# A change to a kernel

A Trainium2 kernel in raw Bass. Each change is traced through the code before it is run; then its result is given, and at the end why.

## The inputs

From the reference program:

~~~python
kernel_name = 'mk_xattn_seq_d4_seqx_r8_91b437'
~~~

The reference program's inputs, by name, type and shape:

~~~text
x: float32 [32, 64, 128]
ctx_1024: float32 [32, 64, 128]
mask_SxS2_ik0: int32 [64, 64]
mask_Bx1x1xS2_if1: int32 [32, 1, 1, 64]
mask_Bx1xSxS2_ff0: float32 [32, 1, 64, 64]
L0_xattn_Wq: float32 [128, 128]
L0_xattn_bq: float32 [128]
L0_xattn_Wk: float32 [128, 128]
L0_xattn_bk: float32 [128]
L0_xattn_Wv: float32 [128, 128]
L0_xattn_bv: float32 [128]
L0_xattn_Wo: float32 [128, 128]
L0_xattn_bo: float32 [128]
L0_xattn_ln_gamma: float32 [128]
L0_xattn_ln_beta: float32 [128]
L1_xattn_self_wq: float32 [128, 128]
L1_xattn_self_bq: float32 [128]
L1_xattn_self_wk: float32 [128, 128]
L1_xattn_self_bk: float32 [128]
L1_xattn_self_wv: float32 [128, 128]
L1_xattn_self_bv: float32 [128]
L1_xattn_self_wo: float32 [128, 128]
L1_xattn_self_bo: float32 [128]
L1_xattn_cross_wq: float32 [128, 128]
L1_xattn_cross_bq: float32 [128]
L1_xattn_cross_wk: float32 [128, 128]
L1_xattn_cross_bk: float32 [128]
L1_xattn_cross_wv: float32 [128, 128]
L1_xattn_cross_bv: float32 [128]
L1_xattn_cross_wo: float32 [128, 128]
L1_xattn_cross_bo: float32 [128]
L1_xattn_ff_w1: float32 [128, 512]
L1_xattn_ff_b1: float32 [512]
L1_xattn_ff_w2: float32 [512, 128]
L1_xattn_ff_b2: float32 [128]
L1_xattn_n1_g: float32 [128]
L1_xattn_n1_b: float32 [128]
L1_xattn_n2_g: float32 [128]
L1_xattn_n2_b: float32 [128]
L1_xattn_n3_g: float32 [128]
L1_xattn_n3_b: float32 [128]
L2_xattn_Wt: float32 [128, 128]
L2_xattn_bt: float32 [128]
L2_xattn_Wv: float32 [128, 128]
L2_xattn_bv: float32 [128]
L2_xattn_Wg: float32 [128, 256]
L2_xattn_bg: float32 [128]
L2_xattn_gamma: float32 [128]
L2_xattn_beta: float32 [128]
L3_xattn_ln1_w: float32 [128]
L3_xattn_ln2_w: float32 [128]
L3_xattn_Wq: float32 [128, 1024]
L3_xattn_Wk: float32 [128, 256]
L3_xattn_Wv: float32 [128, 256]
L3_xattn_Wo: float32 [1024, 128]
L3_xattn_Wgate: float32 [128, 512]
L3_xattn_Wup: float32 [128, 512]
L3_xattn_Wdown: float32 [512, 128]
~~~

## The kernel

This version passes the check below. Parts that the changes do not touch are left out, as marked.

~~~python
from contextlib import ExitStack
import numpy as np
import concourse.bass as bass
from concourse import mybir
F32 = mybir.dt.float32
BF16 = mybir.dt.bfloat16
I32 = mybir.dt.int32
ALU = mybir.AluOpType
ACT = mybir.ActivationFunctionType
AX = mybir.AxisListType
B, S, D = 32, 64, 128
H, DH = 16, 8
GB = 4
GT = GB * S
NG = B // GB
NT = B * S // 128
TG = GT // 128
NPH = 3
NP = H // 2
FF = 512
FT = FF // 128
NKV, HD3 = 4, 64
NQ3 = H // 2
MASKED = -float(2 ** 60)
LN_EPS, RMS_EPS, Q_EPS = 1e-5, 1e-6, 1e-5
SC8 = float(DH) ** -0.5
CV = {n: i for i, n in enumerate(
    ["g0", "b0"] + [f"{k}{p}" for p in range(NPH) for k in ("bq", "bk", "bv")] + [f"b1_{i}" for i in range(FT)]
    + ["bt", "bvis", "bg", "ln1", "ln2"])}
RV = {n: i for i, n in enumerate(["bo0", "bo1", "bo2", "b2", "g1", "be1", "g2", "be2", "g3", "be3", "g4", "be4"])}
C_ID, C_E2, C_E1, C_H2, C_PAIR, C_ROPEQ, C_COS, C_SIN, C_END = 0, 128, 256, 384, 386, 394, 522, 586, 650
NK3 = NKV * HD3
S_BANK, PT_BANK, PV_BANK, A_BANK, B_BANK = (0, 1, 2), (3, 4), 5, 6, 7
S3_BANK, PT3_BANK, RING = (0, 1), 3, (6, 7, 4, 2)
def constants():
# ... lines 36 to 48 left out
    cos, sin = np.cos(ang).T.astype(np.float32), np.sin(ang).T.astype(np.float32)
    sin = np.concatenate([-sin[:HD3 // 2], sin[HD3 // 2:]], 0)
    c[:, C_ROPEQ:C_ROPEQ + 2 * S] = np.tile(np.concatenate([cos, sin], 1), (2, 1)) * np.float32(HD3 ** -0.5)
# ... lines 52 to 54 left out
def build(nc, dr, out):
    with ExitStack() as ctx:
        def sb(name, shape, dt=F32):
            return ctx.enter_context(nc.sbuf_tensor(name, shape, dt))
        def sem(name):
            return ctx.enter_context(nc.semaphore(name))
        x_all = sb("x_all", [128, NT, D])
        wide = sb("wide", [128, 2 * GB * H * S])
        q3 = wide[:, 0:4096].rearrange("p (a b m q) -> p a b m q", a=2, b=GB, m=NQ3)
        k3 = wide[:, 4096:6144].rearrange("p (a b n k) -> p a b n k", a=2, b=GB, n=NKV)
        qc = wide[:, 6144:7168].rearrange("p (a c b q) -> p a c b q", a=2, c=2, b=GB)
        xn_all = wide[:, 0:NT * D].rearrange("p (n d) -> p n d", d=D)
        ctx_t = wide[:, 2048:4096]
        r_op = wide[:, 4096:8192].rearrange("p (a b n k) -> p a b n k", a=2, b=GB, n=NP)
        blocks = sb("blocks", [128, 3584])
        v3 = blocks[:, 0:2048].rearrange("p (a b n d) -> p a b n d", a=2, b=GB, n=2)
        v_bd = blocks[:, 0:2048].rearrange("p (a b d) -> p a b d", a=2, b=GB * NP)
        l_op = blocks[:, 2048:3072].rearrange("p (a b n q) -> p a b n q", a=2, b=GB, n=2)
        k_t = blocks[:, 3072:3584].rearrange("p (a k) -> p a k", a=2)
        late = sb("late", [128, 2 * 8 * GT])
# ... lines 75 to 78 left out
        cst = sb("cst", [128, C_END])
        cv = sb("cv", [128, len(CV)])
        rv = sb("rv", [128, len(RV), D])
        idb = sb("idb", [128, 3, 128], BF16)
        ones = sb("ones", [128, 128])
        wa = sb("wa", [128, NPH, 4, 128])
        w1 = sb("w1", [128, FF])
        w2 = sb("w2", [128, FT, D])
        wl2 = sb("wl2", [128, 4, D])
        wq3 = sb("wq3", [128, H, 128])
        wk3 = sb("wk3", [128, NK3])
        wv3 = sb("wv3", [128, NKV * HD3])
        wo3 = sb("wo3", [128, 8, D])
        wg3 = sb("wg3", [128, 2, FF])
        wd3 = sb("wd3", [128, FT, D])
        mself = sb("mself", [128, S], I32)
        bself = sb("bself", [128, S], BF16)
        bcross = sb("bcross", [128, B * S], BF16)
        m3a = sb("m3a", [128, B, S], BF16)
# ... lines 98 to 165 left out
        ps = ctx.enter_context(nc.psum_tensor("ps", [128, 8, 512], F32))
        ident = cst[:, C_ID:C_ID + 128]
        A, Bk, PV = ps[:, A_BANK, :], ps[:, B_BANK, :], ps[:, PV_BANK, :]
        def col(name):
            i = CV[name]
            return cv[:, i:i + 1]
        def row(name, n=TG):
            return rv[:, RV[name], :].unsqueeze(1).to_broadcast([128, n, D])
        names = """ld_x0 ld_x ld_small ld_rv ld_w0 ld_wa ld_ctx0 ld_ctx ld_w ld_m ld_w3 cst_bf quant q_sum q_abs q_gam q_gc ones_set vz pz
            ln0_mv ln0_ve ln0_r ln0 m_bias m3_split
            pe_in act_in pe_qk dve_l dve_k dve_r pe_v dve_v pe_s dve_max pe_sm act_exp pe_pt act_pt pe_pv act_ot
            pe_ot dve_rc dve_atok pe_at act_at pe_o pool_res dve_y dve_st dve_mv dve_ve pool_r dve_yn pool_yg pool_x
            f_in f_ine f_h f_g f_o f_y f_st f_mv f_ve f_r f_yn f_yg f_x f_res
            v_sum v_mean v_pe v_evac v_half g_max g_max2 g_exp g_er g_sc g_gp g_sig g_w g_f
            g_st g_mv g_ve g_r g_yn g_yg g_x
            h_sq h_ms h_r h_n p_use d_use a_use d_kr d_q s3 s3m s3x s3e s3s s3r s3n t3 t3e pv3 pv3e
            m_sq m_ms m_r m_n m_th st_out""".split()
        sm = {n: sem(n) for n in names}
        block = ctx.enter_context(nc.Block())
        STEPS = (
            (("l_in", 3), ("md", -3), ("in", 1), ("l_text", 3), ("q0", 1), ("l_back", 2), ("q1", 1)),
            (("k", 1), ("q2", 1), ("q3", 1), ("l_gate", 3), ("q4", 1), ("m_in", -2)),
            (("mg0", -2), ("mu0", -2), ("q5", 1), ("kt", 1), ("q6", 1)),
            (("q7", 1), ("mg1", -2), ("mu1", -2), ("v", 1), ("out", -1)),
        )
        ROUNDS = range(-3, NG + 3)
        EARLY = {2: ((-3, 0),), 3: ((-3, 1),), 4: ((-3, 2),), 5: ((-3, 3),), 6: ((-2, 0),), 7: ((-2, 1),), 8: ((-2, 2), (-2, 3))}
        NEARLY = 7
        BY_ACT = ("in", "l_in", "l_text", "l_gate", "l_back", "kt", "v", "m_in")
        def step(r, u):
            return [(what, r + d) for what, d in STEPS[u] if 0 <= r + d < NG]
        order = [use for r in ROUNDS for u in range(GB) for use in step(r, u)]
        slot = {use: n for n, use in enumerate(order)}
        def filled(what, g):
            return slot[what, g] + 1
        def ring_bank(n):
            return (4, 7)[n % 2] if n < NEARLY else RING[n % len(RING)]
        def before(n):
            return max((m for m in range(n) if ring_bank(m) == ring_bank(n)), default=None)
        def bank_of(what, g):
            return ps[:, ring_bank(slot[what, g]), :]
        def released(what, g):
            mine = what in BY_ACT
            return (sm["a_use" if mine else "d_use"],
                    sum((w in BY_ACT) == mine for w, _ in order[:slot[what, g] + 1]))
        NW = NPH * NG
        NS = NPH * B
        def v_slot(u, c, h2):
            return (u % 2) * 16 + (u // 2) * 8 + 2 * c + h2
        @block.sync
        def _(eng):
            x_v = dr["x_tok"].rearrange("(n p) d -> p n d", p=128)
            wa_v = wa[:, :, :, :].rearrange("p a b c -> p (a b c)")
            eng.dma_start(wa_v[:, 0:4 * 128], dr["wa"][:, 0:4 * 128]).then_inc(sm["ld_w0"], 16)
            eng.dma_start(x_all[:, 0:TG, :], x_v[:, 0:TG, :]).then_inc(sm["ld_x0"], 16)
            eng.dma_start(ctx_t[:, 0:GT], dr["ctx_t"][:, 0:GT]).then_inc(sm["ld_ctx0"], 16)
            eng.dma_start(x_all[:, TG:NT, :], x_v[:, TG:NT, :]).then_inc(sm["ld_x"], 16)
            eng.dma_start(ctx_t[:, GT:], dr["ctx_t"][:, GT:]).then_inc(sm["ld_ctx"], 16)
            eng.dma_start(wa_v[:, 4 * 128:], dr["wa"][:, 4 * 128:]).then_inc(sm["ld_wa"], 16)
            eng.dma_start(mself[0:S, :], dr["mask_self"]).then_inc(sm["ld_m"], 16)
            eng.dma_start(mself[S:128, :], dr["mask_self"]).then_inc(sm["ld_m"], 16)
            eng.dma_start(mcross[:, :], dr["mask_cross"].partition_broadcast(128)).then_inc(sm["ld_m"], 16)
            eng.dma_start(w1[:, :], dr["w1"]).then_inc(sm["ld_w"], 16)
            eng.dma_start(w2[:, :, :], dr["w2"].rearrange("(t p) n -> p t n", p=128)).then_inc(sm["ld_w"], 16)
            eng.dma_start(wl2[:, :, :].rearrange("p a b -> p (a b)"), dr["wl2"]).then_inc(sm["ld_w"], 16)
            m3_src = dr["mask_l3"].rearrange("b q k -> q b k")
            for half in range(2):
                eng.dma_start(m3[half * S:(half + 1) * S, :, :], m3_src).then_inc(sm["ld_w3"], 16)
            eng.dma_start(ctx_tok[:, :, :], dr["ctx_tok"].rearrange("(n p) d -> p n d", p=128)).then_inc(sm["ld_w3"], 16)
            for t, n in ((wq3[:, :, :].rearrange("p a b -> p (a b)"), "wq3"),
                         (wk3[:, :], "wk3"),
                         (wv3[:, :], "wv3"), (wo3[:, :, :].rearrange("p a b -> p (a b)"), "wo3"),
                         (wg3[:, :, :].rearrange("p a b -> p (a b)"), "wg3"),
                         (wd3[:, :, :].rearrange("p a b -> p (a b)"), "wd3")):
                eng.dma_start(t, dr[n]).then_inc(sm["ld_w3"], 16)
            o_v = out.rearrange("(n p) d -> p n d", p=128)
            for g in range(NG):
                eng.wait_ge(*released("md", g))
                eng.dma_start(o_v[:, TG * g:TG * g + TG, :], x_all[:, TG * g:TG * g + TG, :])\
                   .then_inc(sm["st_out"], 16)
            eng.wait_ge(sm["st_out"], 16 * NG)
        LD_W3 = 16 * 9
        @block.tensor
        def _(pe):
            mm = nc.tensor.matmul
            pe.wait_ge(sm["ones_set"], 1)
            pe.wait_ge(sm["q_abs"], 1)
            mm(PV[:, 0:4], ones[:, :], qs[:, :], start=True, stop=True).then_inc(sm["q_sum"], 1)
            pe.wait_ge(sm["ld_small"], 32)
# ... lines 255 to 269 left out
            def kv_src(w):
                ph, g = divmod(w, NG)
                return in_t[:, w % 2, :] if ph == 1 else ctx_t[:, g * GT:g * GT + GT]
            def project_qk(w):
                ph = w // NG
                pe.wait_ge(sm["act_in"], w + 1)
                if w == 0:
                    pe.wait_ge(sm["quant"], 1)
                    pe.wait_ge(sm["ld_ctx0"], 16)
                elif w == 1:
                    pe.wait_ge(sm["ld_ctx"], 16)
                elif w == NG:
                    pe.wait_ge(sm["ld_wa"], 16)
                mm(A[:, 0:GT], wa[:, ph, 0, :], in_t[:, w % 2, :], start=True, stop=True)
                mm(A[:, GT:2 * GT], wa[:, ph, 1, :], kv_src(w), start=True, stop=True).then_inc(sm["pe_qk"], 1)
            def project_v(w):
                ph = w // NG
                pe.wait_ge(sm["dve_k"], w + 1)
                for t in range(TG):
                    ins = mm(A[:, t * 128:t * 128 + 128], kv_src(w)[:, t * 128:t * 128 + 128], wa[:, ph, 2, :],
                             start=True, stop=True)
                ins.then_inc(sm["pe_v"], 1)
# ... lines 292 to 313 left out
            def subtract_max(t):
                pe.wait_ge(sm["dve_max"], t + 1)
                mm(ps[:, S_BANK[t % 3], :], idb[:, 0, :], negm[:, t % 4, :].unsqueeze(2).to_broadcast([128, NP, S]),
                   start=False, stop=True, skip_group_check=True).then_inc(sm["pe_sm"], 1)
            def transpose_probs(t):
                pe.wait_ge(sm["act_exp"], t + 1)
                if t >= 2:
                    pe.wait_ge(sm["act_pt"], t - 1)
                for c in range(4):
                    ins = nc.tensor.transpose(ps[:, PT_BANK[t % 2], c * 128:c * 128 + 128],
                                              probs[:, t % 2, c * 128:c * 128 + 128], ident)
                ins.then_inc(sm["pe_pt"], 1)
# ... lines 326 to 339 left out
            def out_tokens(w):
                pe.wait_ge(sm["act_ot"], GB * (w + 1))
                if w >= 1:
                    pe.wait_ge(sm["dve_y"], w)
                for t in range(TG):
                    for h2 in range(2):
                        n = 2 * t + h2
                        ins = nc.tensor.transpose(Bk[:, n * 128:n * 128 + 128],
                                                  o_t[:, w % 2, t, h2, :], ident)
                ins.then_inc(sm["pe_ot"], 1)
            def out_features(w):
                pe.wait_ge(sm["dve_atok"], w + 1)
                for t in range(TG):
                    ins = nc.tensor.transpose(Bk[:, t * 128:t * 128 + 128], a_tok[:, w % 2, t, :], ident)
                ins.then_inc(sm["pe_at"], 1)
            def project_out(w):
                pe.wait_ge(sm["act_at"], w + 1)
                for t in range(TG):
                    ins = mm(Bk[:, t * 128:t * 128 + 128], a_t[:, w % 2, t * 128:t * 128 + 128], wa[:, w // NG, 3, :],
                             start=True, stop=True)
                ins.then_inc(sm["pe_o"], 1)
# ... lines 361 to 387 left out
            def mlp_in(g):
                pe.wait_ge(sm["pool_x"], NG + g + 1)
                for t in range(TG):
                    ins = nc.tensor.transpose(ps[:, PT_BANK[0], t * 128:t * 128 + 128], x_all[:, TG * g + t, :], ident)
                ins.then_inc(sm["f_in"], 1)
            def mlp_up(g):
                pe.wait_ge(sm["f_ine"], g + 1)
                if g >= 2:
                    pe.wait_ge(sm["f_g"], 2 * g - 2)
                for i in range(FT):
                    bank = ((0, 1), (2, 5))[g % 2][i // 2]
                    ins = mm(ps[:, bank, (i % 2) * GT:(i % 2) * GT + GT], w1[:, i * 128:i * 128 + 128], in_t[:, g % 2, :],
                             start=True, stop=True, skip_group_check=True)
                    if i % 2:
                        ins.then_inc(sm["f_h"], 1)
            def mlp_down(g):
                pe.wait_ge(sm["f_g"], 2 * g + 2)
                if g >= 1:
                    pe.wait_ge(sm["f_y"], g)
                for t in range(TG):
                    for i in range(FT):
                        ins = mm(ps[:, A_BANK, t * 128:t * 128 + 128], h_t[:, g % 2, i, t * 128:t * 128 + 128],
                                 w2[:, i, :], start=(i == 0), stop=(i == FT - 1), skip_group_check=True)
                ins.then_inc(sm["f_o"], 1)
# ... lines 412 to 431 left out
            def part_q(g, i):
                if i == 0:
                    pe.wait_ge(*released("in", g))
                for j in range(2):
                    ins = mm(bank_of(f"q{i}", g)[:, j * GT:j * GT + GT], wq3[:, 2 * i + j, :], hn_t[:, g % 2, 0:GT],
                             start=True, stop=True, skip_group_check=True)
                return ins
            def part_kv(what, g):
                for i in range(TG):
                    ins = mm(bank_of(what, g)[:, i * NK3:i * NK3 + NK3], hn_t[:, g % 2, GT + i * 128:GT + i * 128 + 128],
                             (wk3 if what == "k" else wv3)[:, :], start=True, stop=True, skip_group_check=True)
                return ins
            def part_out(g):
                pe.wait_ge(sm["pv3e"], GB * (g + 1))
                for t in range(TG):
                    for i in range(8):
                        ins = mm(bank_of("out", g)[:, t * 128:t * 128 + 128], a3_t[:, g % 2, i, t * 128:t * 128 + 128],
                                 wo3[:, i, :], start=(i == 0), stop=(i == 7), skip_group_check=True)
                return ins
            def part_text(g):
                pe.wait_ge(*released("l_in", g))
                return mm(bank_of("l_text", g)[:, 0:GT], wl2[:, 0, :], xl_t[:, g % 2, :], start=True, stop=True)
            def part_gate(g):
                pe.wait_ge(*released("l_text", g))
                bank = bank_of("l_gate", g)
                for b in range(GB):
                    n = g * GB + b
                    mm(bank[:, GT + b * S:GT + b * S + S], vp[:, n:n + 1].to_broadcast([128, 128]),
                       tp_t[:, g % 2, b * S:b * S + S], start=True, stop=True, skip_group_check=True)
                return mm(bank[:, 0:GT], wl2[:, 2, :], tp_t[:, g % 2, :], start=True, stop=True, skip_group_check=True)
            def part_gate_up(g, j, i):
                if (j, i) == (0, 0):
                    pe.wait_ge(*released("m_in", g))
                for c in range(2):
                    f = 2 * i + c
                    ins = mm(bank_of(("mg", "mu")[j] + str(i), g)[:, c * GT:c * GT + GT], wg3[:, j, f * 128:f * 128 + 128],
                             hm_t[:, g % 2, :], start=True, stop=True, skip_group_check=True)
                return ins
            def part_down(g):
                pe.wait_ge(*released("mu1", g))
                for t in range(TG):
                    for i in range(FT):
                        ins = mm(bank_of("md", g)[:, t * 128:t * 128 + 128], h3[:, i, t * 128:t * 128 + 128], wd3[:, i, :],
                                 start=(i == 0), stop=(i == FT - 1), skip_group_check=True)
                return ins
            def fill(what, g):
                n = slot[what, g]
                if before(n) is not None:
                    pe.wait_ge(*released(*order[before(n)]))
                elif n == 1:
                    pe.wait_ge(sm["dve_y"], NW)
# ... lines 483 to 497 left out
                    ins = part_down(g)
                else:
                    ins = part_gate_up(g, "gu".index(what[1]), int(what[2]))
                ins.then_inc(sm["p_use"], 1)
            def scores3(t):
                g, u = divmod(t, GB)
                gs = g % 2
                bank = ps[:, S3_BANK[t % 2], :]
                if u == 0:
                    pe.wait_ge(sm["d_q"], NQ3 * (g + 1))
                    pe.wait_ge(*released("kt", g))
                if t >= 2:
                    pe.wait_ge(sm["s3x"], t - 1)
                mm(bank, idb[:, 1, :], m3a[:, t, :].unsqueeze(1).to_broadcast([128, NP, S]),
                   start=True, stop=False, skip_group_check=True)
                mm(bank, idb[:, 2, :], m3b[:, t, :].unsqueeze(1).to_broadcast([128, NP, S]),
                   start=False, stop=False, skip_group_check=True)
                for a in range(2):
                    for m in range(4):
                        h, c = (m % 2) * S, (2 * a + m // 2) * 128
                        ins = mm(bank[h:h + S, c:c + 128], q3[:, gs, u, 4 * a + m, :],
                                 k3[:, gs, u, 2 * a:2 * a + 2, :], start=False, stop=True, skip_group_check=True)
                ins.then_inc(sm["s3"], 1)
            def transpose3(t):
                pe.wait_ge(sm["s3n"], t + 1)
                if t >= 1:
                    pe.wait_ge(sm["t3e"], t)
                for c in range(4):
                    ins = nc.tensor.transpose(ps[:, PT3_BANK, c * 128:c * 128 + 128],
                                              probs[:, t % 2, c * 128:c * 128 + 128], ident)
                ins.then_inc(sm["t3"], 1)
            def values3(t):
                g, u = divmod(t, GB)
                pe.wait_ge(sm["t3e"], t + 1)
                if u == 0:
                    pe.wait_ge(*released("v", g))
                if t >= 1:
                    pe.wait_ge(sm["pv3e"], t)
                for a in range(2):
                    ins = mm(PV[:, a * 256:a * 256 + 256], v3[:, g % 2, u, a, :],
                             probs_t[:, t % 2, a * 256:a * 256 + 256], start=True, stop=True, skip_group_check=True)
                ins.then_inc(sm["pv3"], 1)
            def batch_step(r, u):
                t = GB * r + u
# ... lines 542 to 576 left out
        def _(act):
            A_ = nc.scalar.activation
# ... lines 579 to 584 left out
            def evac_in(w):
                ph = w // NG
                act.wait_ge(sm["pe_in"], w + 1)
                if ph == 0:
                    ins = A_(in_t[:, w % 2, :], A[:, 0:GT], ACT.Identity, bias=col("b0"), scale=col("g0"))
                else:
                    ins = A_(in_t[:, w % 2, :], A[:, 0:GT], ACT.Copy)
                ins.then_inc(sm["act_in"], 1)
            def exps(t):
                act.wait_ge(sm["pe_sm"], t + 1)
                A_(probs[:, t % 2, :], ps[:, S_BANK[t % 3], :], ACT.Exp, scale=SC8).then_inc(sm["act_exp"], 1)
            def evac_pt(t):
                act.wait_ge(sm["pe_pt"], t + 1)
                A_(probs_t[:, t % 2, :], ps[:, PT_BANK[t % 2], :], ACT.Copy).then_inc(sm["act_pt"], 1)
            def evac_ot(t):
                w, u = divmod(t, GB)
                act.wait_ge(sm["pe_pv"], t + 1)
                c = (u % 2) * S
                A_(o_t[:, w % 2, u // 2, :, c:c + S], PV[:, u * 128:u * 128 + 128].rearrange("p (h q) -> p h q", h=2),
                   ACT.Copy).then_inc(sm["act_ot"], 1)
            def evac_at(w):
                act.wait_ge(sm["pe_at"], w + 1)
                A_(a_t[:, w % 2, :], Bk[:, 0:GT], ACT.Identity, bias=col(f"bv{w // NG}")).then_inc(sm["act_at"], 1)
# ... lines 608 to 621 left out
            def f_in(g):
                act.wait_ge(sm["f_in"], g + 1)
                A_(in_t[:, g % 2, :], ps[:, PT_BANK[0], 0:GT], ACT.Copy).then_inc(sm["f_ine"], 1)
            def l2_exp(g):
                gs = g % 2
                act.wait_ge(sm["g_max2"], g + 1)
                act.wait_ge(*released("l_gate", g))
                if g >= 2:
                    act.wait_ge(sm["g_f"], g - 1)
                for b in range(GB):
                    ins = A_(ex[:, gs, b, :], agp[:, gs, GT + b * S:GT + b * S + S], ACT.Exp, bias=agm2[:, gs, b:b + 1],
                             scale=2.0, accum_out=exs[:, gs, b:b + 1])
                ins.then_inc(sm["g_exp"], 1)
            def l2_tanh(g):
                act.wait_ge(sm["g_gp"], g + 1)
                if g >= 2:
                    act.wait_ge(sm["g_w"], g - 1)
                A_(gate[:, g % 2, :], gp[:, g % 2, :], ACT.Tanh, bias=bgh[:, :], scale=0.5).then_inc(sm["g_sig"], 1)
            def sq3(g):
                if g >= 2:
                    act.wait_ge(sm["h_n"], g - 1)
                act.wait_ge(sm["g_x"], g + 1)
                for i in range(4):
                    src = x_all[:, TG * g + i, :] if i < 2 else ctx_tok[:, TG * g + i - 2, :]
                    n = 4 * g + i
                    if n >= 2:
                        act.wait_ge(sm["h_sq"], n - 1)
                    A_(sq[:, i % 2, :], src, ACT.Square, accum_out=ss3[:, g % 2, i:i + 1]).then_inc(sm["h_sq"], 1)
            def m_sq(g):
                act.wait_ge(*released("out", g))
                if g >= 2:
                    act.wait_ge(sm["m_n"], g - 1)
                for i in range(TG):
                    n = TG * g + i
                    if n >= 2:
                        act.wait_ge(sm["m_sq"], n - 1)
                    A_(sqm[:, i % 2, :], x_all[:, n, :], ACT.Square, accum_out=ssm[:, g % 2, i:i + 1]).then_inc(sm["m_sq"], 1)
            def rms(g):
                gs = g % 2
                act.wait_ge(sm["h_r"], g + 1)
                if g >= 2:
                    act.wait_ge(sm["p_use"], filled("in", g - 2))
                for i in range(4):
                    src = x_all[:, TG * g + i, :] if i < 2 else ctx_tok[:, TG * g + i - 2, :]
                    ins = A_(hn[:, gs, i, :], src, ACT.Copy, scale=rs3[:, gs, i:i + 1])
                ins.then_inc(sm["h_n"], 1)
            def m_rms(g):
                act.wait_ge(sm["m_r"], g + 1)
                if g >= 2:
                    act.wait_ge(sm["p_use"], filled("m_in", g - 2))
                for i in range(TG):
                    ins = A_(hm[:, g % 2, i, :], x_all[:, TG * g + i, :], ACT.Copy, scale=rsm[:, g % 2, i:i + 1])
                ins.then_inc(sm["m_n"], 1)
            def read(what, g):
                bank = bank_of(what, g)
                gs = g % 2
                act.wait_ge(sm["p_use"], filled(what, g))
                if what == "in":
                    ins = A_(hn_t[:, gs, :], bank, ACT.Copy, scale=col("ln1"))
                elif what == "m_in":
                    ins = A_(hm_t[:, gs, :], bank[:, 0:GT], ACT.Copy, scale=col("ln2"))
                elif what == "l_in":
                    if g >= 2:
                        act.wait_ge(sm["g_f"], g - 1)
                    ins = A_(xl_t[:, gs, :], bank[:, 0:GT], ACT.Copy)
                elif what == "l_text":
                    ins = A_(tp_t[:, gs, :], bank[:, 0:GT], ACT.Identity, bias=col("bt"))
                elif what == "l_gate":
                    if g >= 2:
                        act.wait_ge(sm["g_gp"], g - 1)
                    ins = A_(agp[:, gs, :], bank, ACT.Copy)
                elif what == "l_back":
                    if g >= 2:
                        act.wait_ge(sm["g_yn"], g - 1)
                    ins = A_(fused[:, gs, :], bank[:, 0:GT], ACT.Copy)
                elif what == "kt":
                    for j in range(2):
                        ins = A_(k3[j * S:j * S + S, gs, :, j::2, :].rearrange("p b a k -> p a b k"),
                                 bank[j * S:j * S + S, :].rearrange("p (a b k) -> p a b k", b=GB, k=S), ACT.Copy)
                else:
                    src = bank.rearrange("p (t a j d) -> p j t a d", t=TG, a=2, j=2)
                    dst = v3[:, gs, :, :, :].rearrange("p (t i) a (j d) -> p i j t a d", i=2, j=2)
                    for j in range(2):
                        for i in range(2):
                            ins = A_(dst[j * S:j * S + S, i, j], src[i * S:i * S + S, j], ACT.Copy)
                ins.then_inc(sm["a_use"], 1)
            def m_tanh(g, i):
                act.wait_ge(sm["p_use"], filled(f"mg{i}", g))
                A_(th[i], bank_of(f"mg{i}", g), ACT.Tanh, scale=0.5).then_inc(sm["m_th"], 1)
            def exps3(t):
                act.wait_ge(sm["s3x"], t + 1)
                A_(p3[:, t % 3, :], p3[:, t % 3, :], ACT.Exp).then_inc(sm["s3e"], 1)
            def evac_t3(t):
                act.wait_ge(sm["t3"], t + 1)
                A_(probs_t[:, t % 2, :], ps[:, PT3_BANK, :], ACT.Copy).then_inc(sm["t3e"], 1)
            def evac_pv3(t):
                g, u = divmod(t, GB)
                act.wait_ge(sm["pv3"], t + 1)
                if g >= 2 and u == 0:
                    act.wait_ge(sm["p_use"], filled("out", g - 2))
                A_(a3_t[:, g % 2, :, u * S:u * S + S], PV.rearrange("p (a q) -> p a q", q=S), ACT.Copy)\
                    .then_inc(sm["pv3e"], 1)
# ... lines 724 to 779 left out
        def _(dve):
            V = nc.vector
# ... lines 782 to 806 left out
            def ln0(g):
                dve.wait_ge(sm["ld_x" if g else "ld_x0"], 16)
                if g >= 2:
                    dve.wait_ge(sm["ln0"], g - 1)
                for t in range(TG):
                    V.bn_stats(st[:, g % 2, t, :], x_all[:, TG * g + t, :]).then_inc(sm["ln0_mv"], 1)
                for t in range(TG):
                    dve.wait_ge(sm["ln0_mv"], 4 * g + 1 + t)
                    V.bn_aggr(mv[:, g % 2, t, :], st[:, g % 2, t, :]).then_inc(sm["ln0_mv"], 1)
                dve.wait_ge(sm["ln0_mv"], 4 * g + 4)
                V.tensor_scalar(veps[:, g % 2, :], mv[:, g % 2, :, 1], LN_EPS, None, ALU.add).then_inc(sm["ln0_ve"], 1)
            def ln0_norm(g):
                dve.wait_ge(sm["ln0_r"], g + 1)
                for t in range(TG):
                    ins = V.tensor_scalar(xn_all[:, TG * g + t, :], x_all[:, TG * g + t, :], mv[:, g % 2, t, 0:1],
                                          rstd[:, g % 2, t:t + 1], ALU.subtract, ALU.mult)
                ins.then_inc(sm["ln0"], 1)
            def masks():
                dve.wait_ge(sm["ld_m"], 48)
                V.tensor_scalar(bself[:, :], mself[:, :], 0.0, MASKED, ALU.is_equal, ALU.mult)
                V.tensor_scalar(bcross[:, :], mcross[:, :], 0.0, MASKED, ALU.is_equal, ALU.mult).then_inc(sm["m_bias"], 1)
            def evac_qk(w):
                ph, ws = w // NG, w % 2
                dve.wait_ge(sm["pe_qk"], w + 1)
                for j in range(2):
                    V.tensor_scalar(l_op[:, ws, :, j, :], A[:, 0:GT].rearrange("p (b q) -> p b q", q=S), col(f"bq{ph}"),
                                    cst[:, C_H2 + j:C_H2 + j + 1], ALU.add, ALU.mult)
                V.tensor_scalar(k_t[:, ws, :], A[:, GT:2 * GT], col(f"bk{ph}"), None, ALU.add).then_inc(sm["dve_k"], 1)
                dve.wait_ge(sm["dve_k"], w + 1)
                for p in range(NP):
                    ins = V.tensor_scalar(r_op[:, ws, :, p, :], k_t[:, ws, :].rearrange("p (b k) -> p b k", k=S),
                                          cst[:, C_PAIR + p:C_PAIR + p + 1], None, ALU.mult)
                ins.then_inc(sm["dve_r"], 1)
# ... lines 840 to 852 left out
            def smax(t):
                dve.wait_ge(sm["pe_s"], t + 1)
                if t >= 4:
                    dve.wait_ge(sm["pe_sm"], t - 3)
                V.tensor_reduce(negm[:, t % 4, :], ps[:, S_BANK[t % 3], :].rearrange("p (a k) -> p a k", k=S), AX.X,
                                ALU.max, negate=True).then_inc(sm["dve_max"], 1)
# ... lines 859 to 870 left out
            def layer_norm(src, n, s, gs, st=st, mv=mv, veps=veps):
                for t in range(TG):
                    V.bn_stats(st[:, gs, t, :], src(t)).then_inc(sm[s + "st"], 1)
                for t in range(TG):
                    dve.wait_ge(sm[s + "st"], TG * n + t + 1)
                    V.bn_aggr(mv[:, gs, t, :], st[:, gs, t, :]).then_inc(sm[s + "mv"], 1)
                dve.wait_ge(sm[s + "mv"], TG * n + TG)
                V.tensor_scalar(veps[:, gs, :], mv[:, gs, :, 1], LN_EPS, None, ALU.add).then_inc(sm[s + "ve"], 1)
# ... lines 879 to 892 left out
            def residual_norm(w):
                ws, n = w % 2, w - NG
                if n < 0:
                    return
                dve.wait_ge(sm["pool_r"], n + 1)
                if n >= 2:
                    dve.wait_ge(sm["pool_yg"], n - 1)
                for t in range(TG):
                    ins = V.tensor_scalar(yn[:, ws, t, :], y[:, ws, t, :], mv[:, ws, t, 0:1], rstd[:, ws, t:t + 1],
                                          ALU.subtract, ALU.mult)
                ins.then_inc(sm["dve_yn"], 1)
# ... lines 904 to 953 left out
            NL = 2 * NG
            def l2_max(g):
                gs = g % 2
                dve.wait_ge(*released("l_gate", g))
                V.tensor_reduce(agm[:, gs, :], agp[:, gs, GT:2 * GT].rearrange("p (b k) -> p b k", k=S), AX.X, ALU.max)\
                    .then_inc(sm["g_max"], 1)
                dve.wait_ge(sm["g_max"], g + 1)
                V.tensor_scalar(agm2[:, gs, :], agm[:, gs, :], -2.0, None, ALU.mult).then_inc(sm["g_max2"], 1)
            def l2_gate(g):
                gs = g % 2
                dve.wait_ge(sm["g_exp"], g + 1)
                V.reciprocal(exr[:, gs, :], exs[:, gs, :]).then_inc(sm["g_er"], 1)
                dve.wait_ge(sm["g_er"], g + 1)
                V.tensor_tensor(gvr[:, gs, :], exr[:, gs, :], gv[:, g * GB:g * GB + GB], ALU.mult)
                V.tensor_tensor(vpr[:, gs, :], exr[:, gs, :], vph[:, g * GB:g * GB + GB], ALU.mult).then_inc(sm["g_sc"], 1)
                dve.wait_ge(sm["g_sc"], g + 1)
                if g >= 2:
                    dve.wait_ge(sm["g_sig"], g - 1)
                for b in range(GB):
                    ins = V.scalar_tensor_tensor(gp[:, gs, b * S:b * S + S], ex[:, gs, b, :], gvr[:, gs, b:b + 1],
                                                 agp[:, gs, b * S:b * S + S], ALU.mult, ALU.add)
                ins.then_inc(sm["g_gp"], 1)
            def l2_fuse(g):
                gs = g % 2
                dve.wait_ge(sm["g_sig"], g + 1)
                V.scalar_tensor_tensor(wvis[:, gs, :], gate[:, gs, :], 1.0, ex[:, gs, :, :].rearrange("p b k -> p (b k)"),
                                       ALU.add, ALU.mult).then_inc(sm["g_w"], 1)
                dve.wait_ge(sm["g_w"], g + 1)
                if g >= 2:
                    dve.wait_ge(sm["p_use"], filled("l_back", g - 2))
                for b in range(GB):
                    ins = V.scalar_tensor_tensor(fus[:, gs, b * S:b * S + S], wvis[:, gs, b * S:b * S + S],
                                                 vpr[:, gs, b:b + 1], xl_t[:, gs, b * S:b * S + S], ALU.mult, ALU.add)
                ins.then_inc(sm["g_f"], 1)
            def l2_stats(g):
                dve.wait_ge(*released("l_back", g))
                layer_norm(lambda t: fused[:, g % 2, t * 128:t * 128 + 128], g, "g_", g % 2, st2, mv2, veps2)
            def l2_norm(g):
                gs = g % 2
                dve.wait_ge(sm["g_r"], g + 1)
                if g >= 2:
                    dve.wait_ge(sm["g_x"], g - 1)
                for t in range(TG):
                    ins = V.tensor_scalar(yn2[:, gs, t, :], fused[:, gs, t * 128:t * 128 + 128], mv2[:, gs, t, 0:1],
                                          rstd2[:, gs, t:t + 1], ALU.subtract, ALU.mult)
                ins.then_inc(sm["g_yn"], 1)
            def rms_mean(g):
                dve.wait_ge(sm["h_sq"], 4 * g + 4)
                V.tensor_scalar(ms3[:, g % 2, :], ss3[:, g % 2, :], 1.0 / D, RMS_EPS, ALU.mult, ALU.add)\
                    .then_inc(sm["h_ms"], 1)
            def m_rms_mean(g):
                dve.wait_ge(sm["m_sq"], TG * g + TG)
                V.tensor_scalar(msm[:, g % 2, :], ssm[:, g % 2, :], 1.0 / D, RMS_EPS, ALU.mult, ALU.add)\
                    .then_inc(sm["m_ms"], 1)
            def read_q(g, i):
                if g >= 2 and i == 0:
                    dve.wait_ge(sm["s3"], GB * (g - 1))
                tab = cst[:, C_ROPEQ:C_ROPEQ + 2 * S].rearrange("p (c q) -> p c q", c=2).unsqueeze(2)\
                    .to_broadcast([128, 2, GB, S])
                return V.tensor_tensor(qc[:, i % 2, :, :, :], bank_of(f"q{i}", g).rearrange("p (c b q) -> p c b q", c=2, b=GB),
                                       tab, ALU.mult)
            def sum_q(g, i):
                dve.wait_ge(*released(f"q{i}", g))
                V.tensor_tensor(q3[:, g % 2, :, i, :], qc[:, i % 2, 0, :, :], qc[:, i % 2, 1, :, :], ALU.add)\
                    .then_inc(sm["d_q"], 1)
            def read_k(g):
                half = HD3 // 2
                k = bank_of("k", g).rearrange("p (n d) -> p n d", d=HD3)
                kcv = kc[:, :, :].rearrange("p t (n d) -> p (t n) d", d=HD3)
                ksv = ks[:, :, :].rearrange("p t (n d) -> p (t n) d", d=HD3)
                n = TG * NKV
                V.tensor_tensor(kcv, k, cst[:, C_COS:C_COS + HD3].unsqueeze(1).to_broadcast([128, n, HD3]), ALU.mult)
                for j in range(2):
                    tab = cst[:, C_SIN + j * half:C_SIN + j * half + half].unsqueeze(1).to_broadcast([128, n, half])
                    ins = V.tensor_tensor(ksv[:, :, j * half:j * half + half], k[:, :, (1 - j) * half:(2 - j) * half], tab,
                                          ALU.mult)
                return ins
            def sum_k(g):
                dve.wait_ge(*released("k", g))
                V.tensor_tensor(kc[:, :, :], kc[:, :, :], ks[:, :, :], ALU.add).then_inc(sm["d_kr"], 1)
            def read_x(what, g):
                xs = x_all[:, TG * g:TG * g + TG, :]
                return V.tensor_tensor(xs, bank_of(what, g)[:, 0:GT].rearrange("p (t d) -> p t d", d=D), xs, ALU.add)
            def read_gate(g, i):
                dve.wait_ge(sm["m_th"], 2 * g + i + 1)
                return V.scalar_tensor_tensor(th[i], th[i], 1.0, bank_of(f"mg{i}", g), ALU.add, ALU.mult)
            def read_up(g, i):
                dve.wait_ge(*released(f"mg{i}", g))
                return V.scalar_tensor_tensor(h3[:, 2 * i:2 * i + 2, :].rearrange("p n q -> p (n q)"), th[i], 0.5,
                                              bank_of(f"mu{i}", g), ALU.mult, ALU.mult)
            def read(what, g):
                dve.wait_ge(sm["p_use"], filled(what, g))
                if what[0] == "q":
                    ins = read_q(g, int(what[1]))
                elif what == "k":
                    ins = read_k(g)
                elif what in ("out", "md"):
                    ins = read_x(what, g)
                elif what[1] == "g":
                    ins = read_gate(g, int(what[2]))
                else:
                    ins = read_up(g, int(what[2]))
                ins.then_inc(sm["d_use"], 1)
                if what == "k":
                    sum_k(g)
                elif what[0] == "q":
                    sum_q(g, int(what[1]))
            def smax3(t):
                bank = ps[:, S3_BANK[t % 2], :].rearrange("p (a k) -> p a k", k=S)
                dve.wait_ge(sm["s3"], t + 1)
                if t >= 3:
                    dve.wait_ge(sm["s3n"], t - 2)
                V.tensor_reduce(mx3[:, t % 3, :], bank, AX.X, ALU.max).then_inc(sm["s3m"], 1)
                dve.wait_ge(sm["s3m"], t + 1)
                V.tensor_tensor(p3[:, t % 3, :].rearrange("p (a k) -> p a k", k=S), bank,
                                mx3[:, t % 3, :].unsqueeze(2).to_broadcast([128, NP, S]), ALU.subtract)\
                    .then_inc(sm["s3x"], 1)
            def sum3(t):
                dve.wait_ge(sm["s3e"], t + 1)
                V.tensor_reduce(sm3[:, t % 3, :], p3[:, t % 3, :].rearrange("p (a k) -> p a k", k=S), AX.X, ALU.add)\
                    .then_inc(sm["s3s"], 1)
                dve.wait_ge(sm["s3s"], t + 1)
                V.reciprocal(rc3[:, t % 3, :], sm3[:, t % 3, :]).then_inc(sm["s3r"], 1)
            def batch_step(r, u):
                t = GB * r + u
# ... lines 1079 to 1089 left out
                        l2_fuse(r + 3)
                if u == 0 and 0 <= r + 2 < NG:
                    l2_stats(r + 2)
                if u == 0 and 0 <= r - 2 < NG:
                    m_rms_mean(r - 2)
                if u == 1 and 0 <= r + 3 < NG:
                    l2_max(r + 3)
                if u == 2 and 0 <= r + 3 < NG:
                    l2_gate(r + 3)
                if u == 2 and 0 <= r + 2 < NG:
                    rms_mean(r + 2)
            dve.wait_ge(sm["v_evac"], 2)
            V.tensor_scalar(vph[:, :], vp[:, :], 0.5, None, ALU.mult)
            V.tensor_scalar(bgh[:, :], col("bg"), 0.5, None, ALU.mult).then_inc(sm["v_half"], 1)
            dve.wait_ge(sm["v_half"], 1)
            for g in range(NG):
                gs = g % 2
                dve.wait_ge(sm["f_o"], g + 1)
                dve.wait_ge(sm["f_res"], g + 1)
                V.tensor_tensor(y[:, gs, :, :], ps[:, A_BANK, 0:GT].rearrange("p (t d) -> p t d", d=D),
                                resb[:, gs, :, :], ALU.add).then_inc(sm["f_y"], 1)
                dve.wait_ge(sm["f_y"], g + 1)
                layer_norm(lambda t: y[:, gs, t, :], g, "f_", gs)
# ... lines 1113 to 1127 left out
        def _(pool):
            P = nc.gpsimd
            def rsqrt(dst, src, n, done):
                P.tensor_tensor(dst, src, neghalf[:, 0:n], ALU.pow).then_inc(done, 1)
# ... lines 1132 to 1137 left out
            def ln0_r(g):
                pool.wait_ge(sm["ln0_ve"], g + 1)
                rsqrt(rstd[:, g % 2, :], veps[:, g % 2, :], TG, sm["ln0_r"])
# ... lines 1141 to 1153 left out
            def affine(ve, r, done_yn, yg_s, x_s, n, g, gs, gamma, beta):
                pool.wait_ge(ve, n + 1)
                rsqrt(rstd[:, gs, :], veps[:, gs, :], TG, r)
                scale_shift(done_yn, yg_s, x_s, n, g, gs, gamma, beta, yn, yg)
            def scale_shift(done_yn, yg_s, x_s, n, g, gs, gamma, beta, yn, yg):
                pool.wait_ge(done_yn, n + 1)
                P.tensor_tensor(yg[:, gs, :, :], yn[:, gs, :, :], row(gamma), ALU.mult).then_inc(yg_s, 1)
                pool.wait_ge(yg_s, n + 1)
                P.tensor_tensor(x_all[:, TG * g:TG * g + TG, :], yg[:, gs, :, :], row(beta), ALU.add).then_inc(x_s, 1)
# ... lines 1163 to 1175 left out
            def f_res(g):
                pool.wait_ge(sm["pool_x"], NG + g + 1)
                if g < 2:
                    pool.wait_ge(sm["dve_y"], NW - 1 + g)
                else:
                    pool.wait_ge(sm["f_y"], g - 1)
                P.tensor_tensor(resb[:, g % 2, :, :], x_all[:, TG * g:TG * g + TG, :], row("b2"), ALU.add)\
                    .then_inc(sm["f_res"], 1)
            def probs3(t):
                pool.wait_ge(sm["s3r"], t + 1)
                if t >= 2:
                    pool.wait_ge(sm["t3"], t - 1)
                P.tensor_tensor(probs[:, t % 2, :].rearrange("p (a k) -> p a k", k=S),
                                p3[:, t % 3, :].rearrange("p (a k) -> p a k", k=S),
                                rc3[:, t % 3, :].unsqueeze(2).to_broadcast([128, NP, S]), ALU.mult)\
                    .then_inc(sm["s3n"], 1)
            def batch_step(r, u):
                t = GB * r + u
                if u == 3 and 0 <= r + 2 < NG:
                    pool.wait_ge(sm["h_ms"], r + 3)
                    rsqrt(rs3[:, r % 2, :], ms3[:, r % 2, :], 4, sm["h_r"])
                if 0 <= t - 1 < B:
# ... lines 1198 to 1216 left out
                    batch_step(r, u)
_OUT = (B, S, D)
def kernel(**inputs):
    import concourse.bacc as bacc
    from concourse.bass_utils import run_bass_kernel_spmd as run
    def i(name):
        return np.asarray(inputs[name])
    def heads(a):
        return a.reshape(4, 2, 2, DH, -1).transpose(2, 0, 1, 3, 4).reshape(128, -1)
    def swap(a):
        return a.reshape(D, -1, 2, HD3 // 2)[:, :, ::-1].reshape(D, -1)
    def pairs(a):
        return a.reshape(D, 2, 2, 4, HD3).transpose(0, 1, 3, 2, 4).reshape(D, NQ3, 2 * HD3)
    def p_first(a, t):
        return a.reshape(t, 128, -1).transpose(1, 0, 2).reshape(128, -1)
    L1 = "L1_xattn_"
    wa = [i("L0_xattn_Wq").T, i("L0_xattn_Wk").T, i("L0_xattn_Wv").T, heads(i("L0_xattn_Wo").T)]
    cols = [i("L0_xattn_ln_gamma"), i("L0_xattn_ln_beta"), i("L0_xattn_bq"), i("L0_xattn_bk"),
            heads(i("L0_xattn_bv"))[:, 0]]
    for k in ("self", "cross"):
        wa += [i(f"{L1}{k}_wq"), i(f"{L1}{k}_wk"), i(f"{L1}{k}_wv"), heads(i(f"{L1}{k}_wo"))]
        cols += [i(f"{L1}{k}_bq"), i(f"{L1}{k}_bk"), heads(i(f"{L1}{k}_bv"))[:, 0]]
    cols += [*i(L1 + "ff_b1").reshape(FT, 128), i("L2_xattn_bt"), i("L2_xattn_bv"), i("L2_xattn_bg"),
             i("L3_xattn_ln1_w"), i("L3_xattn_ln2_w")]
    rows = [i(n) for n in ("L0_xattn_bo", L1 + "self_bo", L1 + "cross_bo", L1 + "ff_b2", L1 + "n1_g", L1 + "n1_b",
                           L1 + "n2_g", L1 + "n2_b", L1 + "n3_g", L1 + "n3_b", "L2_xattn_gamma", "L2_xattn_beta")]
    wg = i("L2_xattn_Wg")
    wq, wk = i("L3_xattn_Wq"), i("L3_xattn_Wk")
    wq3 = np.stack([pairs(wq), pairs(swap(wq))], 2)
    wo3 = pairs(i("L3_xattn_Wo").T).transpose(1, 2, 0).reshape(8 * 128, D)
    ctx = i("ctx_1024").reshape(B * S, D)
    arrays = {
        "x_tok": i("x").reshape(B * S, D), "ctx_tok": ctx, "ctx_t": ctx.T,
        "cst": constants(), "cv": np.stack(cols, 1), "rv": np.stack(rows).reshape(1, -1),
        "wa": np.concatenate(wa, 1), "w1": i(L1 + "ff_w1"), "w2": i(L1 + "ff_w2"),
        "wl2": np.concatenate([i("L2_xattn_Wt").T, i("L2_xattn_Wv").T, wg[:, :D].T, wg[:, D:].T], 1),
        "wq3": wq3.reshape(D, -1), "wk3": wk, "wv3": i("L3_xattn_Wv"), "wo3": p_first(wo3, 8),
        "wg3": np.concatenate([i("L3_xattn_Wgate"), i("L3_xattn_Wup")], 1), "wd3": p_first(i("L3_xattn_Wdown"), FT),
# ... lines 1255 to 1259 left out
    dram = {n: nc.dram_tensor("in_" + n, a.shape, mybir.dt.from_np(a.dtype), kind="ExternalInput").ap()
            for n, a in arrays.items()}
    out = nc.dram_tensor("result", (B * S, D), F32, kind="ExternalOutput").ap()
# ... lines 1263 to 1266 left out
~~~

## The check

Each version is built for the chip and then run in the instruction-level simulator with its race detector on. The run must end, and the outputs must be finite and agree with the reference within bounds. A version can fail by a data race, a semaphore race, a deadlock, NaN or inf, wrong values, a read of memory that it has not written, or a refusal by the build. The simulator fills memory that was never written with NaN and refuses most reads of bytes that still belong to an earlier tile.

## Change 1, to the kernel above

~~~diff
--- before.py
+++ after.py
@@ -62,7 +62,7 @@
         wide = sb("wide", [128, 2 * GB * H * S])
         q3 = wide[:, 0:4096].rearrange("p (a b m q) -> p a b m q", a=2, b=GB, m=NQ3)
         k3 = wide[:, 4096:6144].rearrange("p (a b n k) -> p a b n k", a=2, b=GB, n=NKV)
-        qc = wide[:, 6144:7168].rearrange("p (a c b q) -> p a c b q", a=2, c=2, b=GB)
+        qs3 = sb("qs3", [128, 2, GB, NQ3 // 2, S])
         xn_all = wide[:, 0:NT * D].rearrange("p (n d) -> p n d", d=D)
         ctx_t = wide[:, 2048:4096]
         r_op = wide[:, 4096:8192].rearrange("p (a b n k) -> p a b n k", a=2, b=GB, n=NP)
@@ -85,7 +85,7 @@
         w1 = sb("w1", [128, FF])
         w2 = sb("w2", [128, FT, D])
         wl2 = sb("wl2", [128, 4, D])
-        wq3 = sb("wq3", [128, H, 128])
+        wq3 = sb("wq3", [128, NQ3, 128])
         wk3 = sb("wk3", [128, NK3])
         wv3 = sb("wv3", [128, NKV * HD3])
         wo3 = sb("wo3", [128, 8, D])
@@ -178,20 +178,20 @@
             f_in f_ine f_h f_g f_o f_y f_st f_mv f_ve f_r f_yn f_yg f_x f_res
             v_sum v_mean v_pe v_evac v_half g_max g_max2 g_exp g_er g_sc g_gp g_sig g_w g_f
             g_st g_mv g_ve g_r g_yn g_yg g_x
-            h_sq h_ms h_r h_n p_use d_use a_use d_kr d_q s3 s3m s3x s3e s3s s3r s3n t3 t3e pv3 pv3e
+            h_sq h_ms h_r h_n p_use d_use a_use d_kr d_q d_sw d_qp s3 s3m s3x s3e s3s s3r s3n t3 t3e pv3 pv3e
             m_sq m_ms m_r m_n m_th st_out""".split()
         sm = {n: sem(n) for n in names}
         block = ctx.enter_context(nc.Block())
         STEPS = (
             (("l_in", 3), ("md", -3), ("in", 1), ("l_text", 3), ("q0", 1), ("l_back", 2), ("q1", 1)),
-            (("k", 1), ("q2", 1), ("q3", 1), ("l_gate", 3), ("q4", 1), ("m_in", -2)),
-            (("mg0", -2), ("mu0", -2), ("q5", 1), ("kt", 1), ("q6", 1)),
-            (("q7", 1), ("mg1", -2), ("mu1", -2), ("v", 1), ("out", -1)),
+            (("k", 1), ("q2", 1), ("l_gate", 3), ("q3", 1), ("m_in", -2)),
+            (("mg0", -2), ("mu0", -2), ("kt", 1)),
+            (("mg1", -2), ("mu1", -2), ("v", 1), ("out", -1)),
         )
         ROUNDS = range(-3, NG + 3)
         EARLY = {2: ((-3, 0),), 3: ((-3, 1),), 4: ((-3, 2),), 5: ((-3, 3),), 6: ((-2, 0),), 7: ((-2, 1),), 8: ((-2, 2), (-2, 3))}
         NEARLY = 7
-        BY_ACT = ("in", "l_in", "l_text", "l_gate", "l_back", "kt", "v", "m_in")
+        BY_ACT = ("q0", "q1", "q2", "q3", "in", "l_in", "l_text", "l_gate", "l_back", "kt", "v", "m_in")
         def step(r, u):
             return [(what, r + d) for what, d in STEPS[u] if 0 <= r + d < NG]
         order = [use for r in ROUNDS for u in range(GB) for use in step(r, u)]
@@ -239,10 +239,24 @@
                          (wd3[:, :, :].rearrange("p a b -> p (a b)"), "wd3")):
                 eng.dma_start(t, dr[n]).then_inc(sm["ld_w3"], 16)
             o_v = out.rearrange("(n p) d -> p n d", p=128)
-            for g in range(NG):
-                eng.wait_ge(*released("md", g))
-                eng.dma_start(o_v[:, TG * g:TG * g + TG, :], x_all[:, TG * g:TG * g + TG, :])\
-                   .then_inc(sm["st_out"], 16)
+            half = HD3 // 2
+            for r in range(-1, NG + 3):
+                if 0 <= r - 3 < NG:
+                    g = r - 3
+                    eng.wait_ge(*released("md", g))
+                    eng.dma_start(o_v[:, TG * g:TG * g + TG, :], x_all[:, TG * g:TG * g + TG, :])\
+                       .then_inc(sm["st_out"], 16)
+                g = r + 1
+                if g < NG:
+                    for i in range(2):
+                        eng.wait_ge(*released(f"q{2 * i + 1}", g))
+                        if g >= 1:
+                            eng.wait_ge(sm["d_q"], 2 * g + i - 1)
+                        m = slice(4 * i, 4 * i + 4)
+                        for p in range(0, 128, half):
+                            q = p + half if p // half % 2 == 0 else p - half
+                            eng.dma_start(qs3[p:p + half, i, :, :, :], q3[q:q + half, g % 2, :, m, :])\
+                               .then_inc(sm["d_sw"], 16)
             eng.wait_ge(sm["st_out"], 16 * NG)
         LD_W3 = 16 * 9
         @block.tensor
@@ -504,7 +518,7 @@
                 gs = g % 2
                 bank = ps[:, S3_BANK[t % 2], :]
                 if u == 0:
-                    pe.wait_ge(sm["d_q"], NQ3 * (g + 1))
+                    pe.wait_ge(sm["d_q"], 2 * (g + 1))
                     pe.wait_ge(*released("kt", g))
                 if t >= 2:
                     pe.wait_ge(sm["s3x"], t - 1)
@@ -678,6 +692,12 @@
                 act.wait_ge(sm["p_use"], filled(what, g))
                 if what == "in":
                     ins = A_(hn_t[:, gs, :], bank, ACT.Copy, scale=col("ln1"))
+                elif what[0] == "q":
+                    i = int(what[1])
+                    if g >= 2 and i == 0:
+                        act.wait_ge(sm["s3"], GB * (g - 1))
+                    ins = A_(q3[:, gs, :, 2 * i:2 * i + 2, :].rearrange("p b m q -> p m b q"),
+                             bank.rearrange("p (m b q) -> p m b q", m=2, b=GB), ACT.Copy)
                 elif what == "m_in":
                     ins = A_(hm_t[:, gs, :], bank[:, 0:GT], ACT.Copy, scale=col("ln2"))
                 elif what == "l_in":
@@ -1005,17 +1025,15 @@
                 dve.wait_ge(sm["m_sq"], TG * g + TG)
                 V.tensor_scalar(msm[:, g % 2, :], ssm[:, g % 2, :], 1.0 / D, RMS_EPS, ALU.mult, ALU.add)\
                     .then_inc(sm["m_ms"], 1)
-            def read_q(g, i):
-                if g >= 2 and i == 0:
-                    dve.wait_ge(sm["s3"], GB * (g - 1))
-                tab = cst[:, C_ROPEQ:C_ROPEQ + 2 * S].rearrange("p (c q) -> p c q", c=2).unsqueeze(2)\
-                    .to_broadcast([128, 2, GB, S])
-                return V.tensor_tensor(qc[:, i % 2, :, :, :], bank_of(f"q{i}", g).rearrange("p (c b q) -> p c b q", c=2, b=GB),
-                                       tab, ALU.mult)
-            def sum_q(g, i):
-                dve.wait_ge(*released(f"q{i}", g))
-                V.tensor_tensor(q3[:, g % 2, :, i, :], qc[:, i % 2, 0, :, :], qc[:, i % 2, 1, :, :], ALU.add)\
-                    .then_inc(sm["d_q"], 1)
+            def rotate_q(g, i):
+                q = q3[:, g % 2, :, 4 * i:4 * i + 4, :]
+                cos, sin = (cst[:, C_ROPEQ + j * S:C_ROPEQ + j * S + S].unsqueeze(1).unsqueeze(1)
+                            .to_broadcast([128, GB, NQ3 // 2, S]) for j in range(2))
+                dve.wait_ge(sm["d_sw"], 64 * (2 * g + i + 1))
+                V.tensor_tensor(q, q, cos, ALU.mult)
+                V.tensor_tensor(qs3[:, i, :, :, :], qs3[:, i, :, :, :], sin, ALU.mult).then_inc(sm["d_qp"], 1)
+                dve.wait_ge(sm["d_qp"], 2 * g + i + 1)
+                V.tensor_tensor(q, q, qs3[:, i, :, :, :], ALU.add).then_inc(sm["d_q"], 1)
             def read_k(g):
                 half = HD3 // 2
                 k = bank_of("k", g).rearrange("p (n d) -> p n d", d=HD3)
@@ -1043,9 +1061,7 @@
                                               bank_of(f"mu{i}", g), ALU.mult, ALU.mult)
             def read(what, g):
                 dve.wait_ge(sm["p_use"], filled(what, g))
-                if what[0] == "q":
-                    ins = read_q(g, int(what[1]))
-                elif what == "k":
+                if what == "k":
                     ins = read_k(g)
                 elif what in ("out", "md"):
                     ins = read_x(what, g)
@@ -1056,8 +1072,6 @@
                 ins.then_inc(sm["d_use"], 1)
                 if what == "k":
                     sum_k(g)
-                elif what[0] == "q":
-                    sum_q(g, int(what[1]))
             def smax3(t):
                 bank = ps[:, S3_BANK[t % 2], :].rearrange("p (a k) -> p a k", k=S)
                 dve.wait_ge(sm["s3"], t + 1)
@@ -1096,6 +1110,8 @@
                     l2_max(r + 3)
                 if u == 2 and 0 <= r + 3 < NG:
                     l2_gate(r + 3)
+                if u >= 2 and 0 <= r + 1 < NG:
+                    rotate_q(r + 1, u - 2)
                 if u == 2 and 0 <= r + 2 < NG:
                     rms_mean(r + 2)
             dve.wait_ge(sm["v_evac"], 2)
@@ -1223,8 +1239,6 @@
         return np.asarray(inputs[name])
     def heads(a):
         return a.reshape(4, 2, 2, DH, -1).transpose(2, 0, 1, 3, 4).reshape(128, -1)
-    def swap(a):
-        return a.reshape(D, -1, 2, HD3 // 2)[:, :, ::-1].reshape(D, -1)
     def pairs(a):
         return a.reshape(D, 2, 2, 4, HD3).transpose(0, 1, 3, 2, 4).reshape(D, NQ3, 2 * HD3)
     def p_first(a, t):
@@ -1242,7 +1256,7 @@
                            L1 + "n2_g", L1 + "n2_b", L1 + "n3_g", L1 + "n3_b", "L2_xattn_gamma", "L2_xattn_beta")]
     wg = i("L2_xattn_Wg")
     wq, wk = i("L3_xattn_Wq"), i("L3_xattn_Wk")
-    wq3 = np.stack([pairs(wq), pairs(swap(wq))], 2)
+    wq3 = pairs(wq)
     wo3 = pairs(i("L3_xattn_Wo").T).transpose(1, 2, 0).reshape(8 * 128, D)
     ctx = i("ctx_1024").reshape(B * S, D)
     arrays = {
~~~

### Trace

1. The hunks in order.
- `qc` (a view of `wide`, columns 6144:7168) goes; `qs3` [128, 2, 4, 4, 64] F32 is new, 8192 bytes per partition.
- `wq3` shrinks from [128, 16, 128] to [128, 8, 128], 4096 bytes less.
- Semaphores `d_sw` and `d_qp` are added.
- `STEPS` drops q4..q7 and reorders `l_gate`/`q3`; `BY_ACT` gains q0..q3.
- sync: a loop over r interleaves output stores with half-swap DMAs q3 -> qs3, incrementing `d_sw`.
- `scores3`: the `d_q` threshold becomes 2*(g+1).
- ACT `read`: a new q branch copies a PSUM bank into q3.
- DVE: `read_q`/`sum_q` become `rotate_q`, called at u=2,3 for r+1.
- Host: `swap` removed, `wq3 = pairs(wq)`.

2. Space. Net growth is 8192 - 4096 = 4096 bytes per partition. Some of the printed allocations: x_all 16*128*4 = 8192; wide 2*4*16*64 = 8192 elements, 32768; blocks 14336; late 2*8*256*4 = 16384; cst 2600; rv 6144; wa 6144; wq3 now 4096; the other weights about 2048+2048+2048+1024+1024+4096+4096+2048. The names at omitted lines 75-78 and 98-165 prevent a total. Growth is small; no verdict rests on it.

3. Weight layout. `pairs(wq)` has shape (D, 8, 128), where q-pair index m' = 4a+m and 128 = (2, 64). The old `wq3` stack on axis 2 gave (D, 8, 2, 128), flattened to 16 blocks where block 2i was pair i and 2i+1 its swapped form. Now block n is pair n, and `wq3.reshape(D, -1)` is [128, 1024], matching `wq3[:, :, :].rearrange("p a b -> p (a b)")` of [128, 1024]. `part_q` uses blocks 2i+j, i in 0..3, j in 0..1: pairs 0..7 in bank halves j. Each bank holds (m=2, b=4, q=64) = 512. ACT writes `q3[:, gs, :, 2*i:2*i+2, :]` rearranged to p m b q. Source and destination have the same dims. Each side has at most three free dimensions. This is consistent. `pairs` still serves wo3; is `swap` used elsewhere? `wk3` is `wk` with the swap done by `read_k`, so no printed use remains.

4. Does the swap match the old arithmetic? Old partition p = j*64 + d received W swapped, so d<32 got source d+32, times sin with rows -sin for d<32. The new DMA: p=0, half=32: p//32%2==0, q=32, qs3[0:32] <- q3[32:64]; p=32: q=0; p=64: q=96; p=96: q=64. Same swap. `half = HD3 // 2` = 32 is defined. ROPEQ is cos in columns 0:64 and sin in 64:128, with rows over d, columns over S; tile over (2,1). `cst[:, C_ROPEQ + j*S ...]` gives cos then sin. Values agree.

5. Shapes of rotate: `q` is [128, 4 b, 4 m, 64]; cos is [128,64] unsqueezed twice at dim 1, [128,1,1,64], broadcast to [128,4,4,64]. qs3[:, i] is [128, GB, 4, S]. The DMA source `q3[q:q+half, g%2, :, m, :]` is [32, 4, 4, 64]. All match. The q AP: b stride 512, (m q) stride 64 contiguous, so legal. Two SBUF inputs of each tensor_tensor start at partition 0.

6. DMA counts. Each (g, i) issues four DMAs of +16: 64. `rotate_q` waits 64*(2g+i+1). Could increments of group (g,i+1) fill the wait for (g,i)? For i=1 the sync queue waits `released("q3", g)` and, for g>=1, `d_q >= 2g+i-1`. With g=0: i=0 waits q1; i=1 waits q3, with no wait on `d_q`. So the DMAs for (0,0) and (0,1) may be in flight together, and 64 on `d_sw` can be reached by a mixture: for example three DMAs of (0,0) and one of (0,1). For g=1, i=0: wait d_q >= 1, meaning rotate (0,0) is done. rotate (0,1) waits 128.

7. Is that mixture a race here? Question: can the wait `d_sw >= 64` be met by increments other than those of (0,0)? The skill on DMA says two DMAs in flight sharing a semaphore can let a wait pass before the first has landed, and completion is not FIFO per issuing engine. So (0,1) must not be issued before (0,0) completes or the wait at 64 passes. What orders (0,1) issue? `released("q3", 0)`: ACT's a_use count at q3 of group 0. ACT needs p_use for q3, PE fills it at r=-1, u=1. Does any fill or ACT action there depend on rotate (0,0)? `rotate_q(0,0)` runs in DVE batch_step r=-1, u=2, after u=1. The PE needs bank releases for fills up to q3(0); those come from uses earlier in order, at u<=1. None depends on rotate. So (0,1) can issue while (0,0) is still in flight.

8. Same at steady state: (g,1) with g=1 waits d_q >= 2, i.e. rotate(0,1); (1,0) waited d_q >= 1. Rotate (1,0) gives d_q=3, and is not waited by the issue of (1,1). So (1,0) and (1,1) can be in flight together; `d_sw >= 192` for rotate (1,0) can be met by (1,1)'s increments. Every g has the same shape: issuing (g,1) waits d_q >= 2g, while (g,0)'s completion appears only as d_q >= 2g+1.

9. How wide is the gap in practice? (g,0) is issued after q1 is released at u=0; (g,1) after q3 at u=1. Each DMA costs about 2 µs fixed plus 128 KiB of 32 partitions. Between q1 and q3 releases lie k, q2, l_gate fills, with DVE work in between, so (g,0) may often land first; yet nothing orders it. The other passing code shares semaphores across DMAs only with a wait for the full total: ld_w3 16*9, ld_m 48, ld_small 32, ld_w. `st_out` is waited at its total 16*NG. Here intermediate totals are waited, which is new. A detector that judges ordering, not timing, sees rotate (0,0) reading qs3[:,0] written by DMAs that the wait does not prove complete.

10. Data effects in the same spot: `V.tensor_tensor(q, q, cos)` overwrites q3 m 0..3 in place while the swap DMA may read it, ordered only by the same `d_sw` wait. So a false pass also leaves a read/write overlap on q3.

11. Remaining hazards. In-place `q*cos` then add: the final add waits `d_qp >= 2g+i+1`, incremented by the second product only. The first product carries no increment; VectorE's queue is FIFO, and the passing kernel uses this style in `l2_gate` (`gvr` then `vpr` with one increment), so the later completion covers it. Across groups: qs3[:, i] is rewritten by (g,i) after d_q >= 2g+i-1, which is rotate (g-1,i): 2(g-1)+i+1 = 2g+i-1. That closes the WAR on qs3.

12. q3 reuse: ACT at g>=2, i==0 waits s3 >= 4(g-1), covering scores of group g-2. Its earlier reads by DMAs are covered through d_q. Aliases at g=0,1: q3 lies in wide[0:4096], overlapping xn_all and ctx_t, both read by earlier PE work. The old writer was DVE, waiting p_use; ACT now waits p_use too, and PE had passed that phase (k3 kt already relied on it). Fills at n==1 wait `dve_y >= NW`. q0 is filled after those in PE order, so ctx_t reads are done.

13. Deadlock check. sync at r: store g=r-3 waits md(r-3), filled in round r at u=0; then q1(r+1), filled in round r, u=0; q3(r+1), u=1. rotate (r+1) at u=2,3 of round r. The order is monotone; the md order precedes q0, so no cycle. d_q waits refer to the preceding round. `scores3` at u=0 of group g waits 2(g+1), produced in round g-1. The ring count parity: order length is even or odd without effect, since `before` computes releases. NEARLY=7 with EARLY: order at r=-3 holds l_in, l_text, l_gate(0); r=-2 l_in(1), l_text(1), l_back(0), l_gate(1): 7 entries, unchanged by the q moves. ACT's caller for the q reads sits partly in omitted lines.

14. Weighing. The one open fault is the shared `d_sw` with intermediate waits at 64*(2g+1) while (g,1)'s four DMAs may already be counting. It exists from g=0 on. The issue does not wait for it, so this is a wait that different increments can meet: a semaphore race, with a data race on `qs3` behind it. The forecast is that the checker reports the semaphore first.

Verdict before the run: it fails with a semaphore race (chance of passing: 12 in 100).

### Result

The version failed with a semaphore race.

~~~text
SemaphoreRace: DVE (I-7361) waits for semaphore $201 d_sw >= 64, which can be met by SP (I-74) (incremented it to 16), SP (I-75) (incremented it to 32), SP (I-76) (incremented it to 48), SP (I-77) (incremented it to 64) and also by SP (I-79) (incremented it to 80), SP (I-80) (incremented it to 96), SP (I-81) (incremented it to 112), SP (I-82) (incremented it to 128): on hardware the wait may pass after either.
~~~

## Trying a fix

Steps 6 and 7 found it: I-74 to I-77 are the half-swap copies for (0,0), I-79 to I-82 those for (0,1), and DVE's `d_sw >= 64` can count either. Each half needs its own semaphore; the existing `d_q` wait then orders its next reuse, without serializing the halves.

~~~diff
--- before.py
+++ after.py
@@ -179,5 +179,5 @@
             v_sum v_mean v_pe v_evac v_half g_max g_max2 g_exp g_er g_sc g_gp g_sig g_w g_f
             g_st g_mv g_ve g_r g_yn g_yg g_x
-            h_sq h_ms h_r h_n p_use d_use a_use d_kr d_q d_sw d_qp s3 s3m s3x s3e s3s s3r s3n t3 t3e pv3 pv3e
+            h_sq h_ms h_r h_n p_use d_use a_use d_kr d_q d_sw0 d_sw1 d_qp s3 s3m s3x s3e s3s s3r s3n t3 t3e pv3 pv3e
             m_sq m_ms m_r m_n m_th st_out""".split()
         sm = {n: sem(n) for n in names}
@@ -257,5 +257,5 @@
                             q = p + half if p // half % 2 == 0 else p - half
                             eng.dma_start(qs3[p:p + half, i, :, :, :], q3[q:q + half, g % 2, :, m, :])\
-                               .then_inc(sm["d_sw"], 16)
+                               .then_inc(sm[f"d_sw{i}"], 16)
             eng.wait_ge(sm["st_out"], 16 * NG)
         LD_W3 = 16 * 9
@@ -1030,5 +1030,5 @@
                 cos, sin = (cst[:, C_ROPEQ + j * S:C_ROPEQ + j * S + S].unsqueeze(1).unsqueeze(1)
                             .to_broadcast([128, GB, NQ3 // 2, S]) for j in range(2))
-                dve.wait_ge(sm["d_sw"], 64 * (2 * g + i + 1))
+                dve.wait_ge(sm[f"d_sw{i}"], 64 * (g + 1))
                 V.tensor_tensor(q, q, cos, ALU.mult)
                 V.tensor_tensor(qs3[:, i, :, :, :], qs3[:, i, :, :, :], sin, ALU.mult).then_inc(sm["d_qp"], 1)
~~~

Each half now counts four copies, 64 per group, and its next four are issued only after `d_q >= 2g+i-1`, which follows the previous rotation of that half and hence its wait. No foreign increment can fill a wait. One more semaphore is used, and no SBUF. The remaining risk is a hidden fault in the in-place rotation, the strided `q3` accesses or ACT's call order, which likely follows `order`; passing is more likely than not. Chance of passing: 84 in 100.

The patched version passed the check.

The run confirms that splitting `d_sw` by half ends the reported race under this check; the patched version was not run on a chip. The patch cures the fault: the total needed now depends on all four copies of one half. It keeps both halves in flight together and gives up only one more semaphore. The printed code shows no second place to mend. The pair (0,0) and (0,1) that the message names was found in steps 6 and 7; step 8 carries it on to g = 1. All three hunks form one change, and none was tested alone.

## Why change 1 failed

The rule that decides is the Trainium skill's DMA page: two DMAs in flight on one semaphore can fill each other's count, and stale data was measured on trn2. Between DMAs, an increment that the wait did not count is safe only when ordered after that wait or after the increments it counted; the second half's were neither.

Before the change no DMA fed the rotation. `read_q` wrote both products into `qc`, and `sum_q` waited on `released(f"q{i}", g)`, a count raised in order by VectorE alone.

On a chip, the early wait could let `rotate_q` read stale `qs3`, or overwrite `q3` while a DMA still reads it; this was not run.

The trace in hindsight. The forecast was right: steps 6 to 8 decided it. The message confirms the g = 0 case; the g = 1 case of step 8 follows from the code but was not reported separately.

In step 9, counting `ld_w` and `ld_w3` among waits for the full total rests on lines left out, since no wait on either is printed; so does counting `ld_small`, whose copies are not printed. Step 13 rests partly on the unseen ACT caller, and step 11's same-queue claim leans on the style of `l2_gate`.

The overlaps of steps 9 and 10 have the same root as the semaphore race. The pass of the patched version shows no deadlock, space or layout fault under this check, which settles the doubts of steps 2 to 5 and 11 to 13 that far.

To carry over. When a change adds DMAs in several groups on one semaphore and waits at an intermediate total, check that each later group is issued only after the earlier wait has passed, or after the increments which that wait counts have arrived. Otherwise give each group that can be in flight its own semaphore, or wait for the total of all of them.
